# A change to a kernel

A Trainium2 kernel in Tile for eight cores. Each change is traced through the code before it is run; then its result is given, and at the end why.

## The inputs

From the reference program:

~~~python
kernel_name = 'mk_seq_preln_d1_jaxref_r8_94be7d'
_drawn_inputs = setup_float32
def setup_float32(seed: int=0):
    np.random.seed(seed)
    _w = jnp.asarray
    def _L0_attn_setup():
        import jax, jax.numpy as jnp
        import numpy as np
        D_MODEL = 128
        NUM_HEADS = 16
        DEPTH = D_MODEL // NUM_HEADS
        def _split_heads(t, B, S):
            return t.reshape(B, S, NUM_HEADS, DEPTH).transpose(0, 2, 1, 3)
        key = jax.random.key(0)
        ks = jax.random.split(key, 5)
        B, S = (2, 256)
        scale = 1.0 / np.sqrt(D_MODEL)
        return {'x': jax.random.normal(ks[0], (B, S, D_MODEL), dtype=jnp.float32), 'wq': jax.random.normal(ks[1], (D_MODEL, D_MODEL), dtype=jnp.float32) * scale, 'wk': jax.random.normal(ks[2], (D_MODEL, D_MODEL), dtype=jnp.float32) * scale, 'wv': jax.random.normal(ks[3], (D_MODEL, D_MODEL), dtype=jnp.float32) * scale, 'wo': jax.random.normal(ks[4], (D_MODEL, D_MODEL), dtype=jnp.float32) * scale, 'bo': jnp.zeros((D_MODEL,), dtype=jnp.float32)}
    _L0_attn_in = _L0_attn_setup()
    def _L0_ffn_setup():
        import jax, jax.numpy as jnp
        import numpy as np
        TOP_K = 2
        def _mlp(x, w_fc, w_proj):
            return jnp.square(jax.nn.relu(x @ w_fc.T)) @ w_proj.T
        key = jax.random.key(0)
        ks = jax.random.split(key, 6)
        B, S, D, E = (4, 256, 128, 8)
        d_ff = 4 * D
        x = jax.random.normal(ks[0], (B, S, D), dtype=jnp.float32)
        router_w = jax.random.normal(ks[1], (E, D), dtype=jnp.float32) * 0.02
        w_fc = jax.random.normal(ks[2], (E, d_ff, D), dtype=jnp.float32) * 0.02
        w_proj = jax.random.normal(ks[3], (E, D, d_ff), dtype=jnp.float32) * 0.02
        shared_fc = jax.random.normal(ks[4], (d_ff, D), dtype=jnp.float32) * 0.02
        shared_proj = jax.random.normal(ks[5], (D, d_ff), dtype=jnp.float32) * 0.02
        return {'x': x, 'router_w': router_w, 'w_fc': w_fc, 'w_proj': w_proj, 'shared_fc': shared_fc, 'shared_proj': shared_proj}
    _L0_ffn_in = _L0_ffn_setup()
    _d = {'L0_attn_x': _L0_attn_in['x'], 'L0_attn_wq': _L0_attn_in['wq'], 'L0_attn_wk': _L0_attn_in['wk'], 'L0_attn_wv': _L0_attn_in['wv'], 'L0_attn_wo': _L0_attn_in['wo'], 'L0_attn_bo': _L0_attn_in['bo'], 'L0_ffn_router_w': _L0_ffn_in['router_w'], 'L0_ffn_w_fc': _L0_ffn_in['w_fc'], 'L0_ffn_w_proj': _L0_ffn_in['w_proj'], 'L0_ffn_shared_fc': _L0_ffn_in['shared_fc'], 'L0_ffn_shared_proj': _L0_ffn_in['shared_proj']}
    _x0 = _d['L0_attn_x']
    _d['L0_attn_x'] = jax.random.normal(jax.random.fold_in(jax.random.key(0), 1), (32, 256, 128), dtype=_x0.dtype)
    del _x0
    return _d
def setup_float32(seed=0):
    import zlib
    import numpy as np
    out = dict(_drawn_inputs(seed))
    spreads = {'L0_attn_bo': (0.0, 0.1)}
    factors = {'L0_ffn_router_w': 3.234, 'L0_ffn_w_fc': 3.116, 'L0_ffn_w_proj': 2.854}
    for name, (base, spread) in spreads.items():
        noise = np.random.default_rng([zlib.crc32(name.encode()), seed]).standard_normal(out[name].shape)
        drawn = base * np.exp(spread * noise) if base else spread * noise
        out[name] = jnp.asarray(drawn.astype(out[name].dtype))
    for name, factor in factors.items():
        out[name] = (out[name] * factor).astype(out[name].dtype)
    return out
def setup_inputs():
    return {k: jnp.asarray(v).astype(jnp.bfloat16) for k, v in setup_float32(0).items()}
~~~

## The kernel

This version passes the check below.

~~~python
from concourse import bass, mybir
from concourse.libnrt import PhysicalAddress, get_dma_mask_from_physical, logical_to_physical_core_id
from concourse.masks import make_identity
BF = mybir.dt.bfloat16
F32 = mybir.dt.float32
ACTF = mybir.ActivationFunctionType
ALU = mybir.AluOpType
AX = mybir.AxisListType
NB = 4
D = 128
E = 8
SCALE = 1.0 / (8.0 ** 0.5)
def input_shard_spec():
    cores = ("core_a", "core_b", "hbm")
    return {
        "L0_attn_x": (cores, None, None),
        "L0_ffn_w_fc": (cores, None, None),
        "L0_ffn_w_proj": (cores, None, None),
    }
def _rank0_sends(tc, cc, dst, src, sem):
    for arm in tc.SwitchCoreId([mybir.EngineType.Pool], n=128):
        me = arm.logical % 8
        base = arm.logical - me
        root = _phys(base)
        if me:
            cc.remote_dma(dst[:, me], src, remote_sem=sem, pid=root.pnc, routing_id=root.rid,
                          dma_engine_mask=_mask(arm.logical, base))
        else:
            total = sum(bin(_mask(base + r, base)).count("1") for r in range(1, 8))
            cc.wait_entry_barrier(synchronizes=[dst[:]])
            cc.wait_inc(sem, total, acquire=[dst[:]])
def _phys(logical):
    return PhysicalAddress.from_phys(logical_to_physical_core_id(logical))
def _mask(src, dst):
    return get_dma_mask_from_physical(logical_to_physical_core_id(src), logical_to_physical_core_id(dst))
def kernel(tc, ins, outs):
    nc = tc.nc
    x, out = ins["L0_attn_x"], outs[0]
    with (
        tc.sbuf_pool(name="const", bufs=1) as cp,
        tc.sbuf_pool(name="work", bufs=2) as wp,
        tc.sbuf_pool(name="hid", bufs=4) as hp,
        tc.psum_pool(name="big", bufs=3) as pb,
        tc.psum_pool(name="acc", bufs=1) as pa,
        tc.tile_pool(name="dram", bufs=2, space=bass.MemoryType.DRAM) as dp,
    ):
        nc.scalar.preload_act_table_set("natural_log_exp_and_others")
        x_sb = cp.tile([128, NB, 2, D], BF, name="x_sb")
        wts = {}
        for n in ("wq", "wk", "wv", "wo"):
            wts[n] = cp.tile([D, D], BF, name=n)
        bo_b = cp.tile([128, D], BF, name="bo_b")
        rw = cp.tile([E, D], BF, name="rw")
        fc_nat = cp.tile([128, 2, 4, D], BF, name="fc_nat")
        pj_nat = cp.tile([128, 2, 512], BF, name="pj_nat")
        def ldw(eng, n):
            eng.dma_start(out=wts[n][:], in_=ins["L0_attn_" + n][:, :])
        nc.sync.dma_start(out=x_sb[:, 0], in_=x[0].rearrange("(p t) d -> p t d", t=2))
        ldw(nc.scalar, "wk")
        ldw(nc.sync, "wq")
        ldw(nc.scalar, "wv")
        ident = cp.tile([128, 128], BF, name="ident")
        make_identity(nc, ident[:])
        for b in range(1, NB):
            nc.sync.dma_start(out=x_sb[:, b], in_=x[b].rearrange("(p t) d -> p t d", t=2))
        nc.scalar.dma_start(out=fc_nat[:, 0], in_=ins["L0_ffn_w_fc"][0].rearrange("(p c) d -> p c d", c=4))
        nc.scalar.dma_start(out=pj_nat[:, 0], in_=ins["L0_ffn_w_proj"][0])
        nc.sync.dma_start(out=bo_b[:], in_=ins["L0_attn_bo"][None, :].to_broadcast([128, D]))
        ldw(nc.sync, "wo")
        nc.sync.dma_start(out=rw[:], in_=ins["L0_ffn_router_w"][:, :])
        nc.sync.dma_start(out=fc_nat[:, 1], in_=ins["L0_ffn_shared_fc"].rearrange("(p c) d -> p c d", c=4))
        nc.sync.dma_start(out=pj_nat[:, 1], in_=ins["L0_ffn_shared_proj"][:, :])
        eps = cp.tile([128, 1], F32, name="eps")
        nc.gpsimd.memset(eps[:], 1e-5)
        wqp = cp.tile([128, 2, 2, 128], BF, name="wqp")
        wkp = cp.tile([128, 2, 128], BF, name="wkp")
        nc.gpsimd.memset(wqp[:], 0.0)
        nc.gpsimd.memset(wkp[:], 0.0)
        wq4 = wts["wq"][:].rearrange("p (T g j d) -> p T g j d", T=2, g=4, j=2)
        wk4 = wts["wk"][:].rearrange("p (T gj d) -> p T gj d", T=2, d=8)
        wqp4 = wqp[:].rearrange("p T j (g jj d) -> p T j g jj d", g=4, jj=2)
        for j in range(2):
            nc.vector.tensor_copy(out=wqp4[:, :, j, :, j, 0:8], in_=wq4[:, :, :, j, :])
        nc.vector.tensor_copy(out=wkp[:].rearrange("p T (gj d) -> p T gj d", d=16)[:, :, :, 0:8], in_=wk4)
        kbi = cp.tile([128, 1], F32, name="kbi")
        nc.vector.reduce_sum(out=kbi[:], in_=ident[:].rearrange("p (a c) -> p a c", c=16)[:, :, 8], axis=AX.X)
        vm = cp.tile([128, NB, 2, 16, 32], BF, name="vm")
        nc.gpsimd.memset(vm[:], 0.0)
        onesm = cp.tile([128, 16, 32], BF, name="onesm")
        nc.gpsimd.memset(onesm[:], 0.0)
        for j in range(4):
            nc.gpsimd.memset(onesm[:].rearrange("p (g j) c -> p g j c", j=4)[:, :, j, 8 * j:8 * j + 8], 1.0)
        xb = cp.tile([128, NB, 2, D], F32, name="xb")
        rwT = cp.tile([D, E], BF, name="rwT")
        xnT = cp.tile([128, NB, 2, 128], BF, name="xnT")
        kT = cp.tile([128, 2, NB * 256], BF, name="kT")
        qT = cp.tile([128, 2, 2, NB * 256], BF, name="qT")
        wmine = cp.tile([128, 2, 1024], BF, name="wmine")
        wall = cp.tile([128, 8, 1024], BF, name="wall")
        def fcT(e, c):
            return (wmine[:, 1] if e == E else wall[:, e])[:, c * 128:(c + 1) * 128]
        def pjT(e, c):
            return (wmine[:, 1] if e == E else wall[:, e])[:, 512 + c * 128:512 + (c + 1) * 128]
        every = [cp.tile([128, 8, 2 * D], BF, name=f"every{b}") for b in range(NB)]
        def layernorm(src, dst, nt, tag):
            st = wp.tile([128, nt, 6], F32, tag=tag + "st", name="st")
            mv = wp.tile([128, nt, 2], F32, tag=tag + "mv", name="mv")
            for t in range(nt):
                nc.vector.bn_stats(out=st[:, t], in_=src[:, t])
                nc.vector.bn_aggr(out=mv[:, t], in_=st[:, t])
            rs = wp.tile([128, nt], F32, tag=tag + "rs", name="rs")
            nc.scalar.activation(out=rs[:], in_=mv[:, :, 1], func=ACTF.Ln, bias=eps[:])
            nc.scalar.activation(out=rs[:], in_=rs[:], func=ACTF.Exp, scale=-0.5)
            for t in range(nt):
                nc.vector.tensor_scalar(out=dst[:, t], in0=src[:, t], scalar1=mv[:, t, 0:1], scalar2=rs[:, t:t + 1],
                                        op0=ALU.subtract, op1=ALU.mult)
        xns = {}
        bank = [0]
        def bank_tile(name):
            bank[0] ^= 1
            return pa.tile([128, 512], F32, tag=("yp", "m")[bank[0]], name=name)
        def pro_ln(b):
            xns[b] = wp.tile([128, 2, D], BF, tag="xn", name="xn", bufs=4)
            layernorm(x_sb[:, b], xns[b], 2, "l1")
        def pro_t(b):
            pp = bank_tile("pp")
            tpv = pp[:].bitcast(BF)
            for t in range(2):
                nc.tensor.transpose(tpv[:, t * 128:(t + 1) * 128], xns[b][:, t], ident[:])
            nc.vector.tensor_copy(out=xnT[:, b].rearrange("p t n -> p (t n)"), in_=tpv[:, 0:256])
        def pro_k(b):
            xT = xnT[:, b].rearrange("p t n -> p (t n)")
            kp = bank_tile("kp")[:].rearrange("p (T n) -> p T n", T=2)
            for T in range(2):
                nc.tensor.matmul(kp[:, T], lhsT=wkp[:, T], rhs=xT, start=True, stop=True)
            nc.vector.tensor_scalar(out=kT[:, :, 256 * b:256 * b + 256], in0=kp, scalar1=kbi[:], scalar2=None, op0=ALU.add)
        def pro_q(b, T):
            xT = xnT[:, b].rearrange("p t n -> p (t n)")
            act = nc.scalar.copy if b == 0 else nc.vector.tensor_copy
            qp = bank_tile("qp")[:].rearrange("p (j n) -> p j n", j=2)
            for j in range(2):
                nc.tensor.matmul(qp[:, j], lhsT=wqp[:, T, j], rhs=xT, start=True, stop=True)
            act(out=qT[:, T, :, 256 * b:256 * b + 256], in_=qp)
        def pro_v(b):
            xT = xnT[:, b].rearrange("p t n -> p (t n)")
            vp = bank_tile("vp")
            for t in range(2):
                nc.tensor.matmul(vp[:, t * 128:(t + 1) * 128], lhsT=xT[:, t * 128:(t + 1) * 128], rhs=wts["wv"][:], start=True, stop=True)
            for t in range(2):
                vsrc = vp[:, t * 128:(t + 1) * 128].rearrange("p (g j d) -> p g j d", g=4, j=4)
                vd = vm[:, b, t]
                vd = bass.AP(tensor=vd.tensor, offset=vd.offset, ap=[vd.ap[0], [128, 4], [40, 4], [1, 8]])
                nc.vector.tensor_copy(out=vd, in_=vsrc)
        def weights(e):
            pv = pj_nat[:, e].rearrange("p (f c) -> p c f", c=4)
            for half in range(2):
                tpv = bank_tile("tpw")[:].bitcast(BF)
                for c in range(4):
                    nc.tensor.transpose(tpv[:, c * 128:(c + 1) * 128], pv[:, c] if half else fc_nat[:, e, c], ident[:])
                nc.vector.tensor_copy(out=wmine[:, e, half * 512:half * 512 + 512], in_=tpv[:, 0:512])
        def router_w():
            rpv = bank_tile("rps")[:].bitcast(BF)
            nc.tensor.transpose(rpv[:, 0:E], rw[:], ident[0:E, 0:E])
            nc.vector.tensor_copy(out=rwT[:], in_=rpv[:, 0:E])
        P_tiles = {}
        def att_scores(b, i):
            T, kt = i // 2, i % 2
            if i == 0:
                P_tiles[b] = wp.tile([128, 2, 16, 256], BF, tag="P", name="P")
            sps = [pb.tile([128, 2, 2, 256], F32, tag="big", name="sp") for _ in range(2)]
            for gg in range(2):
                for gp in range(2):
                    g = 2 * gp + gg
                    r = slice(32 * g, 32 * g + 32)
                    nc.tensor.matmul(sps[gp][:, gg], lhsT=kT[r, T, b * 256 + kt * 128:b * 256 + kt * 128 + 128],
                                     rhs=qT[r, T, :, b * 256:(b + 1) * 256], start=True, stop=True, tile_position=(32 * g, 0))
            for gp in range(2):
                h0 = 8 * T + 4 * gp
                nc.scalar.activation(out=P_tiles[b][:, kt, h0:h0 + 4].rearrange("p h q -> p (h q)"),
                                     in_=sps[gp][:].rearrange("p g j q -> p (g j q)"), func=ACTF.Exp, scale=SCALE)
        x1s = {}
        def att_out(b):
            P = P_tiles[b]
            nd = pa.tile([128, 2, 256], F32, tag="m", name="nd")
            for w in range(2):
                for j in range(4):
                    for kt in range(2):
                        for g in range(4):
                            h = 4 * g + j
                            lhs = vm[:, b, kt, h] if w == 0 else onesm[:, h]
                            nc.tensor.matmul(nd[32 * g:32 * g + 32, w], lhsT=lhs, rhs=P[:, kt, h],
                                             start=(j == 0 and kt == 0), stop=(j == 3 and kt == 1),
                                             tile_position=(0, 32 * g), skip_group_check=True)
            rec = wp.tile([128, 256], F32, tag="rec", name="rec")
            nc.scalar.activation(out=rec[:], in_=nd[:, 1], func=ACTF.Ln)
            nc.scalar.activation(out=rec[:], in_=rec[:], func=ACTF.Exp, scale=-1.0)
            cT = wp.tile([128, 256], BF, tag="cT", name="cT")
            nc.vector.tensor_mul(out=cT[:], in0=nd[:, 0], in1=rec[:])
            op = pa.tile([128, 512], F32, tag="m", name="op")
            for t in range(2):
                nc.tensor.matmul(op[:, t * 128:(t + 1) * 128], lhsT=cT[:, t * 128:(t + 1) * 128], rhs=wts["wo"][:], start=True, stop=True)
            x1 = wp.tile([128, 2, D], F32, tag="x1", name="x1", bufs=3)
            nc.vector.tensor_add(out=x1[:], in0=op[:, 0:256].rearrange("p (t d) -> p t d", t=2), in1=xb[:, b])
            x1s[b] = x1
        ffn_in = {}
        x2s = {}
        def ffn_prep(b):
            x1 = x1s[b]
            xn = wp.tile([128, 2, D], BF, tag="xn2", name="xn2")
            layernorm(x1, xn, 2, "l2")
            tp = pa.tile([128, 512], F32, tag="m", name="tp2")
            tpv = tp[:].bitcast(BF)
            for t in range(2):
                nc.tensor.transpose(tpv[:, t * 128:(t + 1) * 128], xn[:, t], ident[:])
            x2T = wp.tile([128, 2, 128], BF, tag="x2T", name="x2T")
            nc.vector.tensor_copy(out=x2T[:], in_=tpv[:, 0:256].rearrange("p (t n) -> p t n", t=2))
            lp = pa.tile([128, 512], F32, tag="m", name="lp")
            lg = lp[:, 0:16].rearrange("p (t e) -> p t e", t=2)
            for t in range(2):
                nc.tensor.matmul(lg[:, t], lhsT=x2T[:, t], rhs=rwT[:], start=True, stop=True)
            m8 = wp.tile([128, 2, E], F32, tag="m8", name="m8")
            for t in range(2):
                nc.vector.max(out=m8[:, t], in_=lg[:, t])
            dl = wp.tile([128, 2, E], F32, tag="dl", name="dl")
            nc.vector.tensor_sub(out=dl[:], in0=lg, in1=m8[:, :, 0:1].to_broadcast([128, 2, E]))
            mk = wp.tile([128, 2, E], F32, tag="mk", name="mk")
            nc.vector.tensor_tensor(out=mk[:], in0=lg, in1=m8[:, :, 1:2].to_broadcast([128, 2, E]), op=ALU.is_ge)
            ex = wp.tile([128, 2, 2, E], F32, tag="ex", name="ex")
            nc.scalar.activation(out=ex[:, 0], in_=dl[:], func=ACTF.Exp)
            nc.vector.tensor_mul(out=ex[:, 1], in0=mk[:], in1=ex[:, 0])
            zs = wp.tile([128, 2, 2], F32, tag="zs", name="zs")
            nc.vector.reduce_sum(out=zs[:], in_=ex[:], axis=AX.X)
            dn = wp.tile([128, 2], F32, tag="dn", name="dn")
            nc.vector.scalar_tensor_tensor(out=dn[:], in0=zs[:, 0], scalar=1e-9, in1=zs[:, 1], op0=ALU.mult, op1=ALU.max)
            nc.scalar.activation(out=dn[:], in_=dn[:], func=ACTF.Ln)
            nc.vector.tensor_sub(out=dl[:], in0=dl[:], in1=dn[:].unsqueeze(2).to_broadcast([128, 2, E]))
            nc.scalar.activation(out=dl[:], in_=dl[:], func=ACTF.Exp, scale=0.5)
            sq = wp.tile([128, 2, E], BF, tag="sq", name="sq")
            nc.vector.tensor_mul(out=sq[:], in0=dl[:], in1=mk[:])
            sp = pa.tile([128, 512], F32, tag="m", name="sqp")
            spv = sp[:].bitcast(BF)
            nc.tensor.transpose(spv[0:16, 0:128], sq[:].rearrange("p t e -> p (t e)"), ident[:])
            sqT = wp.tile([16, 128], BF, tag="sqT", name="sqT")
            nc.vector.tensor_copy(out=sqT[:], in_=spv[0:16, 0:128])
            sqd = dp.tile([16, 128], BF, tag="sqd", name="sqd")
            nc.sync.dma_start(out=sqd[:], in_=sqT[:])
            bc = wp.tile([128, 2, E, 128], BF, tag="bc", name="bc")
            nc.sync.dma_start(out=bc[:].rearrange("p t e n -> p (t e n)"),
                              in_=sqd[:].rearrange("r n -> (r n)").unsqueeze(0).to_broadcast([128, 2048]))
            xsT = wp.tile([128, 2, E + 1, 128], BF, tag="xsT", name="xsT")
            for t in range(2):
                nc.vector.tensor_mul(out=xsT[:, t, 0:E], in0=x2T[:, t:t + 1].to_broadcast([128, E, 128]), in1=bc[:, t])
            x2s[b] = x2T
            yp = pa.tile([128, 2, D], F32, tag="yp", name="yp")
            ffn_in[b] = (xsT, yp)
        def ffn_expert(b, i, e):
            xsT, yp = ffn_in[b]
            hps = pb.tile([128, 4, 256], F32, tag="big", name="hps")
            for c in range(4):
                nc.tensor.matmul(hps[:, c], lhsT=fcT(e, c), rhs=(x2s[b][:] if e == E else xsT[:, :, e]), start=True, stop=True)
            hr = hp.tile([128, 4, 256], BF, tag="hr", name="hr")
            hs = hp.tile([128, 4, 256], BF, tag="hs", name="hs")
            if i % 3 != 1:
                nc.scalar.activation(out=hr[:], in_=hps[:], func=ACTF.Relu)
            else:
                nc.vector.tensor_scalar_max(out=hr[:], in0=hps[:], scalar1=0.0)
            if i % 3 == 1:
                nc.gpsimd.tensor_mul(out=hs[:], in0=hr[:], in1=hr[:])
            else:
                nc.vector.tensor_mul(out=hs[:], in0=hr[:], in1=hr[:])
            hss[b, i] = hs
        hss = {}
        def ffn_y(b, i, e):
            yp = ffn_in[b][1]
            hs = hss[b, i]
            for c in range(4):
                for t in range(2):
                    nc.tensor.matmul(yp[:, t], lhsT=hs[:, c, t * 128:(t + 1) * 128], rhs=pjT(e, c),
                                     start=(i == 0 and c == 0 and t == 0), stop=(i == E and c == 3),
                                     skip_group_check=True)
        yo = cp.tile([128, NB, 2, D], BF, name="yo")
        def ffn_out(b):
            xsT, yp = ffn_in[b]
            nc.vector.tensor_add(out=yo[:, b], in0=yp[:], in1=x1s[b][:])
        order = [E] + list(range(E))
        def sends(b):
            _rank0_sends(tc, cc, every[b], yo[:, b].rearrange("p t d -> p (t d)"), cc.sems[b])
            nc.vector.tensor_copy(out=every[b][:, 0], in_=yo[:, b].rearrange("p t d -> p (t d)"))
            ov = out[:, :, :].rearrange("(r b) (p t) d -> b p r (t d)", r=8, t=2)
            (nc.sync if b % 2 else nc.scalar).dma_start(out=ov[b], in_=every[b][:])
        warm = cp.tile([128, 512], BF, name="warm")
        nc.vector.memset(warm[:], 0.0)
        wps = pa.tile([128, 512], F32, tag="m", name="wps")
        for _ in range(10):
            nc.tensor.matmul(wps[:], lhsT=warm[:, 0:128], rhs=warm[:], start=True, stop=True)
        pro_ln(0)
        pro_t(0)
        pro_k(0)
        pro_q(0, 0)
        pro_q(0, 1)
        def send_weights():
            with tc.collective(replica_groups=[list(range(8))], shared_outs=[wall[:]], sems=1) as cw:
                inc = cw.remote_dma_broadcast_einops(wall[:], wmine[:, 0], remote_sem=cw.sems[0], repeat="R p f -> S p R f")
                cw.wait_inc(cw.sems[0], inc, acquire=[wall[:]])
        def early(b):
            for t in range(2):
                nc.gpsimd.tensor_add(out=xb[:, b, t], in0=x_sb[:, b, t], in1=bo_b[:])
        for i in range(2):
            att_scores(0, i)
        for b in range(1, NB):
            pro_ln(b)
            pro_t(b)
            pro_k(b)
            pro_q(b, 0)
            pro_q(b, 1)
            if b < 3:
                att_scores(0, b + 1)
            if b == 1:
                pro_v(0)
                weights(0)
                send_weights()
                router_w()
        for b in range(1, NB):
            pro_v(b)
        weights(1)
        for b in range(NB):
            early(b)
        for b in range(NB):
            nc.gpsimd.memset(every[b][:], 0.0)
        ev = []
        for b in range(NB):
            ev.append((4 * (b + 1) - 0.5, "B", b, 0))
            for i in range(4):
                if b:
                    ev.append((4 * b + i, "A", b, i))
            for i in range(9):
                p = 10 + (9 * b + i) / 3
                ev.append((p, "C", b, i))
                ev.append((p + 0.7, "Y", b, i))
            ev.append((p + 0.8, "O", b, 0))
        ev.sort()
        with tc.collective(replica_groups=[list(range(8))], shared_outs=[every[b][:] for b in range(NB)], sems=NB) as cc:
            for _, k, b, i in ev:
                if k == "A":
                    att_scores(b, i)
                elif k == "B":
                    att_out(b)
                    ffn_prep(b)
                elif k == "C":
                    ffn_expert(b, i, order[i])
                elif k == "Y":
                    ffn_y(b, i, order[i])
                elif k == "O":
                    ffn_out(b)
                    sends(b)
~~~

## The check

Each version is built for the chip and then run in the instruction-level simulator with its race detector on. The run must end, and the outputs must be finite and agree with the reference within bounds. A version can fail by a data race, a semaphore race, a deadlock, NaN or inf, wrong values, a read of memory that it has not written, or a refusal by the build. The simulator fills memory that was never written with NaN and refuses most reads of bytes that still belong to an earlier tile. Tile gives a tile its slot at its first write; tiles of one tag take their slots in the order in which the code first writes them, while other ready work may be reordered; a deadlock over slots is found when the kernel is built.

## Change 1, to the kernel above

~~~diff
--- before.py
+++ after.py
@@ -79,11 +79,12 @@
         wq4 = wts["wq"][:].rearrange("p (T g j d) -> p T g j d", T=2, g=4, j=2)
         wk4 = wts["wk"][:].rearrange("p (T gj d) -> p T gj d", T=2, d=8)
         wqp4 = wqp[:].rearrange("p T j (g jj d) -> p T j g jj d", g=4, jj=2)
-        for j in range(2):
-            nc.vector.tensor_copy(out=wqp4[:, :, j, :, j, 0:8], in_=wq4[:, :, :, j, :])
-        nc.vector.tensor_copy(out=wkp[:].rearrange("p T (gj d) -> p T gj d", d=16)[:, :, :, 0:8], in_=wk4)
         kbi = cp.tile([128, 1], F32, name="kbi")
-        nc.vector.reduce_sum(out=kbi[:], in_=ident[:].rearrange("p (a c) -> p a c", c=16)[:, :, 8], axis=AX.X)
+        def consts():
+            for j in range(2):
+                nc.vector.tensor_copy(out=wqp4[:, :, j, :, j, 0:8], in_=wq4[:, :, :, j, :])
+            nc.vector.tensor_copy(out=wkp[:].rearrange("p T (gj d) -> p T gj d", d=16)[:, :, :, 0:8], in_=wk4)
+            nc.vector.reduce_sum(out=kbi[:], in_=ident[:].rearrange("p (a c) -> p a c", c=16)[:, :, 8], axis=AX.X)
         vm = cp.tile([128, NB, 2, 16, 32], BF, name="vm")
         nc.gpsimd.memset(vm[:], 0.0)
         onesm = cp.tile([128, 16, 32], BF, name="onesm")
@@ -122,25 +123,28 @@
         def pro_ln(b):
             xns[b] = wp.tile([128, 2, D], BF, tag="xn", name="xn", bufs=4)
             layernorm(x_sb[:, b], xns[b], 2, "l1")
-        def pro_t(b):
+        def pro_t(b0, n):
             pp = bank_tile("pp")
             tpv = pp[:].bitcast(BF)
-            for t in range(2):
-                nc.tensor.transpose(tpv[:, t * 128:(t + 1) * 128], xns[b][:, t], ident[:])
-            nc.vector.tensor_copy(out=xnT[:, b].rearrange("p t n -> p (t n)"), in_=tpv[:, 0:256])
+            for b in range(b0, b0 + n):
+                for t in range(2):
+                    c = 2 * (b - b0) + t
+                    nc.tensor.transpose(tpv[:, c * 128:(c + 1) * 128], xns[b][:, t], ident[:])
+            nc.vector.tensor_copy(out=xnT[:, b0:b0 + n].rearrange("p b t n -> p (b t n)"), in_=tpv[:, 0:256 * n])
         def pro_k(b):
             xT = xnT[:, b].rearrange("p t n -> p (t n)")
             kp = bank_tile("kp")[:].rearrange("p (T n) -> p T n", T=2)
             for T in range(2):
                 nc.tensor.matmul(kp[:, T], lhsT=wkp[:, T], rhs=xT, start=True, stop=True)
             nc.vector.tensor_scalar(out=kT[:, :, 256 * b:256 * b + 256], in0=kp, scalar1=kbi[:], scalar2=None, op0=ALU.add)
-        def pro_q(b, T):
+        def pro_q(b):
             xT = xnT[:, b].rearrange("p t n -> p (t n)")
-            act = nc.scalar.copy if b == 0 else nc.vector.tensor_copy
-            qp = bank_tile("qp")[:].rearrange("p (j n) -> p j n", j=2)
-            for j in range(2):
-                nc.tensor.matmul(qp[:, j], lhsT=wqp[:, T, j], rhs=xT, start=True, stop=True)
-            act(out=qT[:, T, :, 256 * b:256 * b + 256], in_=qp)
+            qp = pb.tile([128, 2, 2, 256], F32, tag="big", name="qp")
+            for T in range(2):
+                for j in range(2):
+                    nc.tensor.matmul(qp[:, T, j], lhsT=wqp[:, T, j], rhs=xT, start=True, stop=True)
+                act = nc.vector.tensor_copy if (T and b) else nc.scalar.copy
+                act(out=qT[:, T, :, 256 * b:256 * b + 256], in_=qp[:, T])
         def pro_v(b):
             xT = xnT[:, b].rearrange("p t n -> p (t n)")
             vp = bank_tile("vp")
@@ -166,7 +170,7 @@
         def att_scores(b, i):
             T, kt = i // 2, i % 2
             if i == 0:
-                P_tiles[b] = wp.tile([128, 2, 16, 256], BF, tag="P", name="P")
+                P_tiles[b] = wp.tile([128, 2, 16, 256], BF, tag="P", name="P", bufs=3)
             sps = [pb.tile([128, 2, 2, 256], F32, tag="big", name="sp") for _ in range(2)]
             for gg in range(2):
                 for gp in range(2):
@@ -181,7 +185,8 @@
         x1s = {}
         def att_out(b):
             P = P_tiles[b]
-            nd = pa.tile([128, 2, 256], F32, tag="m", name="nd")
+            bt = "yp" if b == 0 else "m"
+            nd = pa.tile([128, 2, 256], F32, tag=bt, name="nd")
             for w in range(2):
                 for j in range(4):
                     for kt in range(2):
@@ -196,7 +201,7 @@
             nc.scalar.activation(out=rec[:], in_=rec[:], func=ACTF.Exp, scale=-1.0)
             cT = wp.tile([128, 256], BF, tag="cT", name="cT")
             nc.vector.tensor_mul(out=cT[:], in0=nd[:, 0], in1=rec[:])
-            op = pa.tile([128, 512], F32, tag="m", name="op")
+            op = pa.tile([128, 512], F32, tag=bt, name="op")
             for t in range(2):
                 nc.tensor.matmul(op[:, t * 128:(t + 1) * 128], lhsT=cT[:, t * 128:(t + 1) * 128], rhs=wts["wo"][:], start=True, stop=True)
             x1 = wp.tile([128, 2, D], F32, tag="x1", name="x1", bufs=3)
@@ -205,16 +210,17 @@
         ffn_in = {}
         x2s = {}
         def ffn_prep(b):
+            bt = "yp" if b == 0 else "m"
             x1 = x1s[b]
             xn = wp.tile([128, 2, D], BF, tag="xn2", name="xn2")
             layernorm(x1, xn, 2, "l2")
-            tp = pa.tile([128, 512], F32, tag="m", name="tp2")
+            tp = pa.tile([128, 512], F32, tag=bt, name="tp2")
             tpv = tp[:].bitcast(BF)
             for t in range(2):
                 nc.tensor.transpose(tpv[:, t * 128:(t + 1) * 128], xn[:, t], ident[:])
             x2T = wp.tile([128, 2, 128], BF, tag="x2T", name="x2T")
             nc.vector.tensor_copy(out=x2T[:], in_=tpv[:, 0:256].rearrange("p (t n) -> p t n", t=2))
-            lp = pa.tile([128, 512], F32, tag="m", name="lp")
+            lp = pa.tile([128, 512], F32, tag=bt, name="lp")
             lg = lp[:, 0:16].rearrange("p (t e) -> p t e", t=2)
             for t in range(2):
                 nc.tensor.matmul(lg[:, t], lhsT=x2T[:, t], rhs=rwT[:], start=True, stop=True)
@@ -237,7 +243,7 @@
             nc.scalar.activation(out=dl[:], in_=dl[:], func=ACTF.Exp, scale=0.5)
             sq = wp.tile([128, 2, E], BF, tag="sq", name="sq")
             nc.vector.tensor_mul(out=sq[:], in0=dl[:], in1=mk[:])
-            sp = pa.tile([128, 512], F32, tag="m", name="sqp")
+            sp = pa.tile([128, 512], F32, tag=bt, name="sqp")
             spv = sp[:].bitcast(BF)
             nc.tensor.transpose(spv[0:16, 0:128], sq[:].rearrange("p t e -> p (t e)"), ident[:])
             sqT = wp.tile([16, 128], BF, tag="sqT", name="sqT")
@@ -293,11 +299,6 @@
         wps = pa.tile([128, 512], F32, tag="m", name="wps")
         for _ in range(10):
             nc.tensor.matmul(wps[:], lhsT=warm[:, 0:128], rhs=warm[:], start=True, stop=True)
-        pro_ln(0)
-        pro_t(0)
-        pro_k(0)
-        pro_q(0, 0)
-        pro_q(0, 1)
         def send_weights():
             with tc.collective(replica_groups=[list(range(8))], shared_outs=[wall[:]], sems=1) as cw:
                 inc = cw.remote_dma_broadcast_einops(wall[:], wmine[:, 0], remote_sem=cw.sems[0], repeat="R p f -> S p R f")
@@ -305,31 +306,45 @@
         def early(b):
             for t in range(2):
                 nc.gpsimd.tensor_add(out=xb[:, b, t], in0=x_sb[:, b, t], in1=bo_b[:])
-        for i in range(2):
-            att_scores(0, i)
+        with tc.manual_schedule(engines={mybir.EngineType.DVE}):
+            pro_ln(0)
+            consts()
+            pro_t(0, 1)
+            pro_k(0)
+            pro_q(0)
+            att_scores(0, 0)
+            pro_ln(1)
+        pro_ln(2)
+        pro_ln(3)
+        att_scores(0, 1)
+        pro_t(1, 3)
+        pro_v(0)
+        pro_k(1)
+        pro_q(1)
+        att_scores(0, 2)
+        att_scores(0, 3)
+        early(0)
+        router_w()
+        att_out(0)
+        ffn_prep(0)
+        weights(0)
+        send_weights()
+        pro_k(2)
+        pro_q(2)
+        pro_v(1)
+        pro_k(3)
+        pro_q(3)
+        pro_v(2)
+        pro_v(3)
+        weights(1)
         for b in range(1, NB):
-            pro_ln(b)
-            pro_t(b)
-            pro_k(b)
-            pro_q(b, 0)
-            pro_q(b, 1)
-            if b < 3:
-                att_scores(0, b + 1)
-            if b == 1:
-                pro_v(0)
-                weights(0)
-                send_weights()
-                router_w()
-        for b in range(1, NB):
-            pro_v(b)
-        weights(1)
-        for b in range(NB):
             early(b)
         for b in range(NB):
             nc.gpsimd.memset(every[b][:], 0.0)
         ev = []
         for b in range(NB):
-            ev.append((4 * (b + 1) - 0.5, "B", b, 0))
+            if b:
+                ev.append((4 * (b + 1) - 0.5, "B", b, 0))
             for i in range(4):
                 if b:
                     ev.append((4 * b + i, "A", b, i))
~~~

### Trace

**Step 1. The hunks in order.**
- The three copies into `wqp`/`wkp` and the `kbi` sum move into `consts()`, called later.
- `pro_t(b0, n)` transposes several batches into one `bank_tile`, with a single copy to `xnT[:, b0:b0 + n]`.
- `pro_q(b)` takes one two-bank `big` tile in place of two `bank_tile`s, with ACT and DVE copies.
- Tag `P` gets `bufs=3`.
- For b == 0, `nd`, `op`, `tp2`, `lp` and `sqp` use tag `yp` instead of `m`.
- The prologue is reordered. `tc.manual_schedule(engines={DVE})` wraps its start, and `att_out(0)` and `ffn_prep(0)` run before `weights(0)` and `send_weights()`.
- `ev` loses its "B" event for b = 0.

**Step 2. Do `wqp`, `wkp` and `kbi` exist before they are read?** `nc.gpsimd.memset(wqp[:], 0.0)` and the `wkp` memset stay at the top, ahead of every call. `consts()` runs after `pro_ln(0)` and before `pro_k(0)` and `pro_q(0)`, the first readers. `wq4` and `wk4` view tiles whose DMAs were issued earlier, and `ident` is made earlier. `kbi` is allocated outside and filled inside. The writers therefore precede the readers in program order, and Tile makes its semaphores from that order. Closed.

**Step 3. `pro_t` sizes.** `pp` is 512 fp32, so as bf16 it has 1024 columns.
- `pro_t(0, 1)`: c = 0, 1, and the copy takes `tpv[:, 0:256]`.
- `pro_t(1, 3)`: b = 1 gives c = 0, 1; b = 2 gives 2, 3; b = 3 gives 4, 5. The last column is 768, inside the 2 KiB bank. The output `xnT[:, 1:4]` is 3·2·128 = 768 contiguous elements.

Each transpose writes a unit-step run of 128 two-byte elements that starts on a 4-byte boundary. By the Trainium skill's PSUM page, such pairs land at their own addresses, and such a two-byte transpose overwrites whatever its flag. Six in one bank do no harm. All four `xn` tiles have slots (`bufs=4`), and `pro_ln(1)`, `(2)` and `(3)` come before `pro_t(1, 3)`.

**Step 4. `pro_q` in a `big` tile.** The tile holds 2·2·256 fp32 = 4 KiB, two banks. `qp[:, T, j]` is 1 KiB, so T picks the bank and each matmul stays in one. Within a bank, j = 0 and j = 1 both have `start=True`. The second clears the bits of the first, but no further matmul adds to the first, so its data stays.

Is there a bank conflict? For b = 1 ACT copies bank T = 0 and DVE copies bank T = 1. PE writes T = 1 while ACT may read T = 0. These are different banks, and Tile orders same-bank pairs. Shapes on both sides are [128, 2, 256]. Both ACT and DVE may read PSUM and write bf16 to SBUF. Legal.

**Step 5. The `big` slots.** PSUM: three `big` tiles make 6 banks, and `yp` and `m` make 2, which is 8 of 8 with no new tag. First writes run qp(0); sp, sp of `att_scores(0, 0)`; sp, sp of (0, 1); qp(1); then the rest. The fourth tile takes the slot of qp(0), freed by two ACT copies that depend only on earlier matmuls. The fifth takes the slot of a score tile, freed by its Exp. Each release depends on work already issued. The last trip, qp(3), takes the slot of an earlier score or qp tile whose ACT or DVE reader comes earlier in the code. No cycle.

**Step 6. Tags `yp` and `m` in the prologue.** `bank` starts at 0, so the first tile is `m`. The sequence is wps m, pp(0) m, kp(0) yp, pp(1..3) m, vp(0) yp, kp(1) m, rps yp, then nd, op, tp2, lp, sqp on yp, weights(0) m and yp, kp(2) m, vp(1) yp, kp(3) m, vp(2) yp, vp(3) m, weights(1) yp and m.

Each has a single slot, so each must be finished before the next of its tag. `nd` is last read by the `cT` multiply, and `op` needs `cT`, so that order holds. `op` is last read by the `x1` add, and `tp2` comes from `x1`. `lp` is last read by `dl` and `mk`, before `sqp`. No tile needs its successor.

**Step 7. The accumulator `yp` of batch 0.** `ffn_prep(0)` now calls `yp = pa.tile([128, 2, D], F32, tag="yp", ...)` before `weights(0)`, `pro_v` and `weights(1)` take the same tag. Would it hold the only slot and deadlock them? Tile gives the slot at the first write, which is `ffn_y(0, 0, E)` at key 10.7. All the bank tiles are written before that in the code and are copied out by DVE. For batch 1, the first write is at 13.7, after `ffn_out(0)` at 12.67 + 0.8 = 13.47. Batches 1 to 3 use `m` for attention, so nothing interleaves with the open accumulation. The suspicion falls.

**Step 8. Inputs of the early `att_out(0)` and `ffn_prep(0)`.**
- `P_tiles[0]`: i = 0..3 are all issued, covering h0 = 0, 4, 8, 12 for both kt.
- `vm[:, 0]`: memset, then `pro_v(0)`.
- `onesm`: memset at the top.
- `xb[:, 0]`: `early(0)`.
- `rwT`: `router_w()`.
- `wts["wo"]`: DMA.

All precede. `early` for 1..3 comes before the event loop, and `pro_v(1..3)` before `att_out(1..3)`. `weights(0)` precedes `send_weights()`, which reads `wmine[:, 0]`. `weights(1)` precedes `ffn_expert` with e == E. The `wait_inc` acquiring `wall` keeps its place before every `wall` reader.

**Step 9. Rings in SBUF.** `xsT` and `x2T` have two slots. Batch 2's prep at 11.5 needs batch 0's `xsT` slot, read until C(0, 8) at 12.67, later in the code. Moving batch 0 earlier does not alter this: B(2) and C(0, 8) keep their keys. Other ready work may pass the waiting multiply, and batch 0's experts need nothing from batch 2's prep. `x1` with three slots: batch 3 at 15.5, batch 0 freed at 13.47.

Space: `P` adds 16 KiB. Const is about 75 KiB, `P` 48, other work about 28, `hid` 16, in all about 167 KiB plus small padded tiles, well under 208.

**Step 10. `manual_schedule`.** If DVE is held to code order inside the block, the order is layernorm 0, the const copies, the `xnT` copy, the `kT` add, layernorm 1. For b == 0 both `pro_q` copies are on ACT. Each waits only on earlier DVE, PE, ACT, Pool or DMA work, so a fixed order cannot cycle. The helper's definition is not printed.

**Step 11. Events and collectives.** `p` is still set in the inner loop before `"O"`. `B` runs for b = 1..3, so `ffn_in[0]` and `x1s[0]` come from the prologue. `send_weights()` closes its block before `cc` opens. The memsets of `every` still precede `cc`, and the sends and `cc.sems[b]` are untouched.

**Step 12. Weighing.** No fault was found. The riskiest new access is the `yp` bank shared by batch 0's attention chain and the later accumulator, closed by the first write in `ffn_y(0, 0, E)` coming after every other `yp` user of the prologue. What remains is slot ordering under the manual block. The forecast is that the version passes.

Verdict before the run: it passes the check (chance of passing: 84 in 100).

### Result

The version passed the check.

## Why change 1 passed

A near version read memory that it had not written, or went out of bounds:

~~~text
concourse.bass_interp.WorkerFailure: Worker process crashed during simulation: 1 (exit code 1), 2 (exit code 1), 3 (exit code 1), 4 (exit code 1), 5 (exit code 1), 6 (exit code 1), 7 (exit code 1), 8 (exit code 1)
Worker 1 raised RuntimeError: Attempt to read data for sbuf tensor xb_155 (id: 22) accessed memory that's uninitialized
(The other workers' errors are in this exception's `raised`, and on stderr.)
~~~

From that version to this one:

~~~diff
--- before.py
+++ after.py
@@ -324,9 +324,10 @@
         att_scores(0, 2)
         att_scores(0, 3)
+        early(0)
+        router_w()
         att_out(0)
         ffn_prep(0)
         weights(0)
         send_weights()
-        router_w()
         pro_k(2)
         pro_q(2)
@@ -337,5 +338,5 @@
         pro_v(3)
         weights(1)
-        for b in range(NB):
+        for b in range(1, NB):
             early(b)
         for b in range(NB):
~~~

The place most likely to break is the early `att_out(0)`, now called before the event loop. Its last instruction adds `in1=xb[:, b]`, and `ffn_prep(0)` reads `rwT` as `rhs=rwT[:]`. Only `early(b)` writes `xb[:, b]`, and only `router_w()` writes `rwT`. In this version `early(0)` and `router_w()` stand just ahead of `att_out(0)`, and the later loop is `for b in range(1, NB)`.

The near version called `att_out(0)` with `early(0)` still in the later `for b in range(NB)` loop and `router_w()` after `send_weights()`. Tile builds its dependencies from the order of the code, so a read placed before its write does not wait for that write. The message, "sbuf tensor xb_155 ... accessed memory that's uninitialized", fits the `xb[:, 0]` operand of the `x1` add; it names the tensor, while the slice is inferred. `rwT` stood in the same wrong order there, but that read comes after the failing one and was not reported.

In the kernel before the change, `att_out(0)` ran as an event, after `early` and `router_w()`. The rule comes from the check's text and the message: a read of never-written memory, such as this one of `xb`, can be refused.

On a chip. No chip run of this version is shown, and a pass in the simulator leaves that open.

The trace in hindsight. The forecast was right, and step 8 decided it: it pairs `xb[:, 0]` with `early(0)` and `rwT` with `router_w()`, the two writers that the near version had too late. The final weighing instead named the `yp` bank as the riskiest access, which was not where the near version broke. Step 7's account holds: `ffn_y(0, 0, E)` at 10.7 is the first write of the accumulator, and `ffn_out(0)` at 13.47 precedes batch 1's at 13.7.

Step 10 rested on the unprinted definition of `manual_schedule`; the pass settles that doubt for this order, as it does step 5's slot order.

To carry over. When a stage is moved out of a late loop to an earlier point, list every tile it reads and check that the call that writes each one now stands before it in the code.
